# Rescheduling the attention-A aux-bank steps with their vector-engine side work, and adding filler matmuls around the main loops

A Trainium2 kernel in raw Bass, reviewed for correctness before it was run.

## The reference

~~~python
import numpy as np
import jax
import jax.numpy as jnp
def _softmax(x, axis=-1):
    return jax.nn.softmax(x, axis=axis)
def _gelu(x):
    return jax.nn.gelu(x, approximate=True)
def _silu(x):
    return jax.nn.silu(x)
def _sigmoid(x):
    return jax.nn.sigmoid(x)
def _layernorm(x, axis=-1, eps=1e-05):
    m = jnp.mean(x, axis=axis, keepdims=True)
    v = jnp.var(x, axis=axis, keepdims=True)
    return (x - m) / jnp.sqrt(v + eps)
def _scatter_add(tgt, idx, src, axis=0):
    return tgt.at[idx].add(src)
def _segment_sum(src, seg, n):
    return jax.ops.segment_sum(src, seg, n)
kernel_name = 'mk_hybrid_d1_jaxref_r8_16ada8'
def setup_inputs(seed: int=0):
    np.random.seed(seed)
    _w = jnp.asarray
    def _L0_attn_a_setup():
        import jax, jax.numpy as jnp
        import numpy as np
        D_MODEL = 128
        N_HEADS = 16
        HEAD_DIM = D_MODEL // N_HEADS
        D_LATENT = 32
        LAMBDA_DECAY = 0.01
        TIME_STEP = 0.01
        CLAMP = 10000.0
        def _reference_tuple_inner(x, Wq, Wk, Wv, Wo, W_down_kv, W_up_k, W_up_v):
            B, S, _ = x.shape
            q = x @ Wq
            k = x @ Wk
            v = x @ Wv
            latent_kv = (k + v) @ W_down_kv
            k_rec = latent_kv @ W_up_k
            v_rec = latent_kv @ W_up_v
            def heads(t):
                return t.reshape(B, S, N_HEADS, HEAD_DIM).transpose(0, 2, 1, 3)
            qh, kh, vh = (heads(q), heads(k_rec), heads(v_rec))
            scale = 1.0 / (jnp.sqrt(jnp.float32(D_MODEL)) + 1e-08)
            scores = jnp.einsum('bhqd,bhkd->bhqk', qh, kh) * scale
            scores = jnp.clip(jnp.nan_to_num(scores, nan=-1000000000.0), -CLAMP, CLAMP)
            idx = jnp.arange(S, dtype=jnp.float32)
            decay = jnp.exp(-LAMBDA_DECAY * TIME_STEP * jnp.abs(idx[:, None] - idx[None, :]))
            scores = scores * decay[None, None, :, :]
            scores = jnp.clip(jnp.nan_to_num(scores, nan=-1000000000.0), -CLAMP, CLAMP)
            attn = jax.nn.softmax(scores, axis=-1)
            out = jnp.einsum('bhqk,bhkd->bhqd', attn, vh)
            out = out.transpose(0, 2, 1, 3).reshape(B, S, D_MODEL)
            return (out @ Wo, latent_kv)
        key = jax.random.key(seed)
        ks = jax.random.split(key, 8)
        B, S = (2, 256)
        def w(k, i, o):
            return jax.random.normal(k, (i, o), dtype=jnp.float32) * 0.02
        return {'x': jax.random.normal(ks[0], (B, S, D_MODEL), dtype=jnp.float32), 'Wq': w(ks[1], D_MODEL, D_MODEL), 'Wk': w(ks[2], D_MODEL, D_MODEL), 'Wv': w(ks[3], D_MODEL, D_MODEL), 'Wo': w(ks[4], D_MODEL, D_MODEL), 'W_down_kv': w(ks[5], D_MODEL, D_LATENT), 'W_up_k': w(ks[6], D_LATENT, D_MODEL), 'W_up_v': w(ks[7], D_LATENT, D_MODEL)}
    _L0_attn_a_in = _L0_attn_a_setup()
    def _L0_attn_b_setup():
        import jax, jax.numpy as jnp
        import numpy as np
        B, S, D = (2, 256, 128)
        H = 16
        HD = D // H
        THETA = 1000.0
        SCALE = 0.02
        def _rope(t, cos, sin):
            even = t[..., ::2]
            odd = t[..., 1::2]
            return jnp.concatenate([even * cos - odd * sin, odd * cos + even * sin], axis=-1)
        key = jax.random.key(seed)
        k0, k1, k2, k3, k4 = jax.random.split(key, 5)
        x = jax.random.normal(k0, (B, S, D), dtype=jnp.float32)
        wq = SCALE * jax.random.normal(k1, (D, D), dtype=jnp.float32)
        wk = SCALE * jax.random.normal(k2, (D, HD), dtype=jnp.float32)
        wv = SCALE * jax.random.normal(k3, (D, HD), dtype=jnp.float32)
        wo = SCALE * jax.random.normal(k4, (D, D), dtype=jnp.float32)
        return {'x': x, 'wq': wq, 'wk': wk, 'wv': wv, 'wo': wo}
    _L0_attn_b_in = _L0_attn_b_setup()
    def _L0_ffn_setup():
        import jax, jax.numpy as jnp
        import numpy as np
        DIM = 128
        def _reference_tuple_inner(x, W_r, W_k, W_v, mu_r, mu_k):
            B, T, C = x.shape
            x_prev = jnp.concatenate([jnp.zeros((B, 1, C), x.dtype), x[:, :-1, :]], axis=1)
            xr = mu_r * x + (1.0 - mu_r) * x_prev
            xk = mu_k * x + (1.0 - mu_k) * x_prev
            r = jax.nn.sigmoid(jnp.einsum('btc,dc->btd', xr, W_r))
            k = jnp.einsum('btc,dc->btd', xk, W_k)
            k_act = jnp.square(jax.nn.relu(k))
            out = r * jnp.einsum('btc,dc->btd', k_act, W_v)
            new_state = x[:, -1, :]
            return (out, new_state)
        key = jax.random.key(seed)
        ks = jax.random.split(key, 6)
        B, T, C = (8, 256, DIM)
        x = jax.random.normal(ks[0], (B, T, C), dtype=jnp.float32)
        s = 1.0 / np.sqrt(C)
        W_r = jax.random.uniform(ks[1], (C, C), jnp.float32, -s, s)
        W_k = jax.random.uniform(ks[2], (C, C), jnp.float32, -s, s)
        W_v = jax.random.uniform(ks[3], (C, C), jnp.float32, -s, s)
        mu_r = jax.random.uniform(ks[4], (C,), jnp.float32)
        mu_k = jax.random.uniform(ks[5], (C,), jnp.float32)
        return {'x': x, 'W_r': W_r, 'W_k': W_k, 'W_v': W_v, 'mu_r': mu_r, 'mu_k': mu_k}
    _L0_ffn_in = _L0_ffn_setup()
    _d = {'L0_attn_a_x': _L0_attn_a_in['x'], 'L0_attn_a_Wq': _L0_attn_a_in['Wq'], 'L0_attn_a_Wk': _L0_attn_a_in['Wk'], 'L0_attn_a_Wv': _L0_attn_a_in['Wv'], 'L0_attn_a_Wo': _L0_attn_a_in['Wo'], 'L0_attn_a_W_down_kv': _L0_attn_a_in['W_down_kv'], 'L0_attn_a_W_up_k': _L0_attn_a_in['W_up_k'], 'L0_attn_a_W_up_v': _L0_attn_a_in['W_up_v'], 'L0_attn_b_wq': _L0_attn_b_in['wq'], 'L0_attn_b_wk': _L0_attn_b_in['wk'], 'L0_attn_b_wv': _L0_attn_b_in['wv'], 'L0_attn_b_wo': _L0_attn_b_in['wo'], 'L0_ffn_W_r': _L0_ffn_in['W_r'], 'L0_ffn_W_k': _L0_ffn_in['W_k'], 'L0_ffn_W_v': _L0_ffn_in['W_v'], 'L0_ffn_mu_r': _L0_ffn_in['mu_r'], 'L0_ffn_mu_k': _L0_ffn_in['mu_k']}
    _x0 = _d['L0_attn_a_x']
    _d['L0_attn_a_x'] = jax.random.normal(jax.random.fold_in(jax.random.key(seed), 1), (8, 512, 128), dtype=_x0.dtype)
    del _x0
    return _d
def reference(L0_attn_a_x, L0_attn_a_Wq, L0_attn_a_Wk, L0_attn_a_Wv, L0_attn_a_Wo, L0_attn_a_W_down_kv, L0_attn_a_W_up_k, L0_attn_a_W_up_v, L0_attn_b_wq, L0_attn_b_wk, L0_attn_b_wv, L0_attn_b_wo, L0_ffn_W_r, L0_ffn_W_k, L0_ffn_W_v, L0_ffn_mu_r, L0_ffn_mu_k):
    def _L0_attn_a_ref(x, Wq, Wk, Wv, Wo, W_down_kv, W_up_k, W_up_v):
        import jax, jax.numpy as jnp
        import numpy as np
        D_MODEL = 128
        N_HEADS = 16
        HEAD_DIM = D_MODEL // N_HEADS
        D_LATENT = 32
        LAMBDA_DECAY = 0.01
        TIME_STEP = 0.01
        CLAMP = 10000.0
        def _reference_tuple_inner(x, Wq, Wk, Wv, Wo, W_down_kv, W_up_k, W_up_v):
            B, S, _ = x.shape
            q = x @ Wq
            k = x @ Wk
            v = x @ Wv
            latent_kv = (k + v) @ W_down_kv
            k_rec = latent_kv @ W_up_k
            v_rec = latent_kv @ W_up_v
            def heads(t):
                return t.reshape(B, S, N_HEADS, HEAD_DIM).transpose(0, 2, 1, 3)
            qh, kh, vh = (heads(q), heads(k_rec), heads(v_rec))
            scale = 1.0 / (jnp.sqrt(jnp.float32(D_MODEL)) + 1e-08)
            scores = jnp.einsum('bhqd,bhkd->bhqk', qh, kh) * scale
            scores = jnp.clip(jnp.nan_to_num(scores, nan=-1000000000.0), -CLAMP, CLAMP)
            idx = jnp.arange(S, dtype=jnp.float32)
            decay = jnp.exp(-LAMBDA_DECAY * TIME_STEP * jnp.abs(idx[:, None] - idx[None, :]))
            scores = scores * decay[None, None, :, :]
            scores = jnp.clip(jnp.nan_to_num(scores, nan=-1000000000.0), -CLAMP, CLAMP)
            attn = jax.nn.softmax(scores, axis=-1)
            out = jnp.einsum('bhqk,bhkd->bhqd', attn, vh)
            out = out.transpose(0, 2, 1, 3).reshape(B, S, D_MODEL)
            return (out @ Wo, latent_kv)
        return _reference_tuple_inner(x, Wq, Wk, Wv, Wo, W_down_kv, W_up_k, W_up_v)[0]
    def _L0_attn_b_ref(x, wq, wk, wv, wo):
        import jax, jax.numpy as jnp
        import numpy as np
        B, S, D = (2, 256, 128)
        H = 16
        HD = D // H
        THETA = 1000.0
        SCALE = 0.02
        def _rope(t, cos, sin):
            even = t[..., ::2]
            odd = t[..., 1::2]
            return jnp.concatenate([even * cos - odd * sin, odd * cos + even * sin], axis=-1)
        b, s, d = x.shape
        freqs = 1.0 / THETA ** (jnp.arange(0, HD, 2, dtype=jnp.float32) / HD)
        ang = jnp.arange(s, dtype=jnp.float32)[:, None] * freqs[None, :]
        cos, sin = (jnp.cos(ang), jnp.sin(ang))
        q = (x @ wq.T).reshape(b, s, H, HD).transpose(0, 2, 1, 3)
        k = x @ wk
        v = x @ wv
        q = _rope(q, cos[None, None], sin[None, None])
        k = _rope(k, cos[None], sin[None])
        scores = jnp.einsum('bhqd,bkd->bhqk', q, k) / np.float32(np.sqrt(HD))
        causal = jnp.triu(jnp.ones((s, s), dtype=bool), 1)
        scores = jnp.where(causal[None, None], -jnp.inf, scores)
        w = jax.nn.softmax(scores, axis=-1)
        out = jnp.einsum('bhqk,bkd->bhqd', w, v)
        out = out.transpose(0, 2, 1, 3).reshape(b, s, d)
        return out @ wo.T
    def _L0_ffn_ref(x, W_r, W_k, W_v, mu_r, mu_k):
        import jax, jax.numpy as jnp
        import numpy as np
        DIM = 128
        def _reference_tuple_inner(x, W_r, W_k, W_v, mu_r, mu_k):
            B, T, C = x.shape
            x_prev = jnp.concatenate([jnp.zeros((B, 1, C), x.dtype), x[:, :-1, :]], axis=1)
            xr = mu_r * x + (1.0 - mu_r) * x_prev
            xk = mu_k * x + (1.0 - mu_k) * x_prev
            r = jax.nn.sigmoid(jnp.einsum('btc,dc->btd', xr, W_r))
            k = jnp.einsum('btc,dc->btd', xk, W_k)
            k_act = jnp.square(jax.nn.relu(k))
            out = r * jnp.einsum('btc,dc->btd', k_act, W_v)
            new_state = x[:, -1, :]
            return (out, new_state)
        return _reference_tuple_inner(x, W_r, W_k, W_v, mu_r, mu_k)[0]
    x = L0_attn_a_x
    x = x + _L0_attn_a_ref(_layernorm(x, axis=-1), L0_attn_a_Wq, L0_attn_a_Wk, L0_attn_a_Wv, L0_attn_a_Wo, L0_attn_a_W_down_kv, L0_attn_a_W_up_k, L0_attn_a_W_up_v)
    x = x + _L0_ffn_ref(_layernorm(x, axis=-1), L0_ffn_W_r, L0_ffn_W_k, L0_ffn_W_v, L0_ffn_mu_r, L0_ffn_mu_k)
    x = x + _L0_attn_b_ref(_layernorm(x, axis=-1), L0_attn_b_wq, L0_attn_b_wk, L0_attn_b_wv, L0_attn_b_wo)
    x = x + _L0_ffn_ref(_layernorm(x, axis=-1), L0_ffn_W_r, L0_ffn_W_k, L0_ffn_W_v, L0_ffn_mu_r, L0_ffn_mu_k)
    return x
_drawn_inputs = setup_inputs
def setup_inputs(seed=0):
    import zlib
    import numpy as np
    out = dict(_drawn_inputs(seed))
    spreads = {}
    factors = {'L0_attn_a_Wq': 8.0,
     'L0_attn_a_Wk': 8.0,
     'L0_attn_a_Wv': 8.0,
     'L0_attn_a_Wo': 8.0,
     'L0_attn_a_W_down_kv': 8.0,
     'L0_attn_a_W_up_k': 8.0,
     'L0_attn_a_W_up_v': 8.0,
     'L0_attn_b_wq': 8.0,
     'L0_attn_b_wk': 8.0,
     'L0_attn_b_wv': 8.0,
     'L0_attn_b_wo': 8.0,
     'L0_ffn_mu_r': 12.088}
    for name, (base, spread) in spreads.items():
        noise = np.random.default_rng([zlib.crc32(name.encode()), seed]).standard_normal(out[name].shape)
        drawn = base * np.exp(spread * noise) if base else spread * noise
        out[name] = jnp.asarray(drawn.astype(out[name].dtype))
    for name, factor in factors.items():
        out[name] = (out[name] * factor).astype(out[name].dtype)
    return out
~~~

## The kernel before

This version passed the check below.

Parts that the change does not touch are left out, as marked.

~~~python
import numpy as np
import concourse.bass as bass
import concourse.mybir as mybir
from contextlib import ExitStack
F32 = mybir.dt.float32
BF16 = mybir.dt.bfloat16
I32 = mybir.dt.int32
ALU = mybir.AluOpType
ACT = mybir.ActivationFunctionType
AX = mybir.AxisListType
P = 128
B, S = 8, 512
TILES = S // P
H, HD = 16, 8
LAT = 32
HALF = H // 2
GROUPS = 4
CLAMP = 10000.0
EPS = 1e-5
DECAY = 0.01 * 0.01
LIMIT = 60.0
SCALE_A = float(np.float32(1.0) / (np.sqrt(np.float32(P)) + np.float32(1e-8)))
SCALE_B = float(np.float32(1.0) / np.float32(np.sqrt(HD)))
Q_PARTS = (0, 0, 0, 1, 1, 2)
K_PARTS = (0, 1, 2, 0, 1, 0)
TERMS = len(Q_PARTS)
STACK = 72
QM, QP, KP, KM = range(4)
PARTS_OF = {QM: Q_PARTS, QP: Q_PARTS, KP: K_PARTS, KM: K_PARTS}
UP_K, UP_V = 0, 1
PACK_FIRST = [("identity", P), ("wk_a", P), ("wv_a", P), ("w_down", LAT), ("wq_a", P)]
PACK_FOLD = [("fold_down", S), ("fold_up", S)]
PACK_REST = [("wo_a", P), ("wq_b", P), ("wq_b_swapped", P), ("wk_b", P), ("wk_b_swapped", P), ("wv_b", HD),
             ("wo_b", P), ("w_r", P), ("w_k", P), ("w_v", P), ("mu_r", 1), ("mu_k", 1),
             ("diag_decay", P), ("diag_causal", P), ("head_mask", H), ("rope_cos", S), ("rope_sin", S)]
PACKS = {"first": PACK_FIRST, "fold": PACK_FOLD, "rest": PACK_REST}
class Job:
    def __init__(self, kind, it, step, first):
        self.kind, self.it, self.step, self.first = kind, it, step, first
        self.chunks = 32 if kind == "A" else 24
    def at(self, per, base):
        fixed = self.first * per + base
        return fixed if self.it is None else self.it * (self.step * per) + fixed
    def n(self, more=0):
        return self.at(1, (0 if self.kind == "A" else B) + more)
    def burst(self, more=0):
        return self.at(8, (0 if self.kind == "A" else 8 * B) + more)
    def chunk(self, more=0):
        return self.at(self.chunks, (0 if self.kind == "A" else 32 * B) + more)
    def aux(self, more=0):
        return self.at(AUX_PER_JOB[self.kind], AUX_BASE[self.kind] + more)
    @property
    def known(self):
        return self.first + (0 if self.kind == "A" else B)
    def slot_of(self, c):
        return (self.first * self.chunks + (0 if self.kind == "A" else 32 * B) + c) % 3
def pre_kind(n):
    return None if n == 2 * B - 1 else "A" if n < B - 1 else "B"
def aux_steps(n):
    nxt = pre_kind(n)
    if nxt == "A":
        steps = [(0, "a", "norms"), (0, "b", "pre_xt"), (1, "a", "q"), (1, "b", "k"), (3, "b", "v"), (7, "a", "o_first")]
        post = [(2, "a", "o_second"), (2, "b", "o_t"), (3, "a", "wo"), (4, "b", "post_xt"),
                (5, "b", "ffn_k"), (6, "a", "ffn_r"), (6, "b", "ffn_v")]
    else:
        steps = [(0, "a", "norms"), (7, "b", "o_first")]
        post = [(2, "a", "o_second"), (2, "b", "o_t"), (3, "b", "wo"), (5, "a", "post_xt"),
                (6, "a", "ffn_k"), (6, "b", "ffn_r"), (7, "a", "ffn_v")]
    if nxt == "B":
        steps += [(0, "b", "pre_xt"), (1, "a", "k"), (1, "b", "k_swapped"), (3, "a", "q"), (4, "a", "q_swapped"),
                  (4, "b", "v")]
    return sorted(steps + (post if n else []))
AUX_PROLOGUE = ["w_sum_t", "w_lat_t", "pre_xt", "q", "w_kk", "w_vv", "k", "v"]
AUX_TAIL = ["o_second", "o_t", "wo", "post_xt", "ffn_k", "ffn_r", "ffn_v"]
def aux_before(n):
    return len(AUX_PROLOGUE) + sum(len(aux_steps(m)) for m in range(n))
GENERAL_SEMS = """x_loaded tables_loaded stats_done parts_done squares_done var_sum_done var_done rstd_done normed_done
    xt_done xt_copied proj_done rot_step proj_copied head_picked scores_done w_step weighted sum_step max_done
    exp_done pt_done pt_copied o_done o_scaled ot_done ot_copied wo_done x_done mix_step mixed k_done relu_done
    k_acted ffn_done gate_done gated_done stored""".split()
AUX_PER_JOB = {"A": len(aux_steps(1)), "B": len(aux_steps(B + 1))}
AUX_BASE = {"A": aux_before(1) - AUX_PER_JOB["A"], "B": aux_before(B)}
def aux_index(job, name):
    k = [s[2] for s in aux_steps(job.known)].index(name)
    return aux_before(0) + k if job.known == 0 else job.aux(k)
def build(nc, dram, out):
    with ExitStack() as ctx:
        def sb(name, shape, dt=F32):
            return ctx.enter_context(nc.sbuf_tensor(name, shape, dt))
        def sem(name):
            return ctx.enter_context(nc.semaphore(name))
        X = sb("residual", [P, B, TILES, P])
        packs, w = {}, {}
        for pack, members in PACKS.items():
            packs[pack] = sb("pack_" + pack, [P, sum(c for _, c in members)])
            at = 0
            for name, cols in members:
                w[name] = packs[pack][:, at:at + cols]
                at += cols
        w_up = sb("w_up", [LAT, 2, P])
# ... lines 101 to 109 left out
        ln_names = "mean_sum mean_dif m2_sum mean dif_sq var_p var_eps rstd".split()
        ln = {side: {n: sb(f"{side}_{n}", [P, TILES]) for n in ln_names} for side in ("pre", "post")}
        for side in ("pre", "post"):
            ln[side]["stats"] = sb(side + "_stats", [P, TILES, 6])
            ln[side]["normed"] = sb(side + "_normed", [P, TILES, P])
# ... lines 115 to 119 left out
        squares = sb("squares", [P, 2, S], BF16)
        norms = sb("norms", [64, 2 * B])
        v_stage = sb("v_stage", [P, TILES, P])
        v_heads = sb("v_heads", [P, 2, TILES, HALF, 32])
# ... lines 124 to 126 left out
        o_tok = sb("o_tok", [P, TILES, P])
        o_t = sb("o_t", [P, S])
        part_r, part_k, mix_r, mix_k, relu_k, act_k, gate, gated = [
            sb(n, [P, S]) for n in "part_r part_k mix_r mix_k relu_k act_k gate gated".split()]
# ... lines 131 to 133 left out
        psum = ctx.enter_context(nc.psum_tensor("scores", [P, 3 * 1024], F32))
        slots = [psum[:, 1024 * i:1024 * (i + 1)] for i in range(3)]
        o_bank = ctx.enter_context(nc.psum_tensor("o_bank", [P, S], F32))
        aux = ctx.enter_context(nc.psum_tensor("aux_bank", [P, S], F32))
# ... lines 138 to 148 left out
        o_copied = sem("o_copied")
        roped = {QM: sem("roped_q"), KP: sem("roped_k")}
        part_step = [sem(f"part_step_{v}") for v in range(4)]
        parts_done = [sem(f"parts_done_{v}") for v in range(4)]
        stacked = [[sem(f"stacked_{v}_{half}") for half in range(2)] for v in range(4)]
        squared = sem("squared")
        stacks_zeroed = [sem("stacks_zeroed_0"), sem("stacks_zeroed_1")]
        v_placed = [sem("v_placed_0"), sem("v_placed_1")]
        lns = {side: {n: sem(f"{side}_{n}_done") for n in ("stats", "parts", "squares", "var_sum", "var", "rstd", "normed")}
               for side in ("pre", "post")}
        inv_done = sem("inv_done")
        prev_scaled_k, prev_scaled_r, mixed_k, mixed_r = sem("prev_scaled_k"), sem("prev_scaled_r"), sem("mixed_k"), sem("mixed_r")
# ... lines 161 to 198 left out
        ATT = {0: 0, 2: 1}
        FFN = {1: 0, 3: 1}
        ident = w["identity"]
        g = {"decay": probs[:, 0, :, 0:S], "causal": probs[:, 0, :, S:2 * S]}
        stats, normed, xt = ln["pre"]["stats"], ln["pre"]["normed"], ln["post"]["xt"]
        mean_sum, mean_dif, m2_sum, mean, dif_sq, var_p, var_eps, rstd = [ln["pre"][n] for n in ln_names]
        q_t, k_t, rot, q_head = folded
# ... lines 206 to 241 left out
        def general_pe(pe):
            def transposed(n):
                pe.wait_ge(s["normed_done"], n)
                for t in range(TILES):
                    last = pe.transpose(ps_t[:, t * P:(t + 1) * P], normed[:, t, :], ident)
                last.then_inc(s["xt_done"], 1)
            for phase in range(4):
                with pe.Fori(0, B) as b:
# ... lines 250 to 294 left out
                    else:
                        nf = b + (FFN[phase] * B + 1)
                        pe.wait_ge(s["mixed"], nf)
                        pe.matmul(ps_k, w["w_k"], mix_k[:], start=True, stop=True).then_inc(s["k_done"], 1)
                        for t in range(TILES):
                            pe.matmul(ps_q[:, t * P:(t + 1) * P], mix_r[:, t * P:(t + 1) * P], w["w_r"],
# ... lines 301 to 306 left out
        def general_dve(dve):
            dve.wait_ge(s["tables_loaded"], 32)
            dve.wait_ge(s["x_loaded"], 16)
            for phase in range(4):
                with dve.Fori(0, B) as b:
# ... lines 312 to 337 left out
                    if phase in ATT:
# ... lines 339 to 390 left out
                        dve.wait_ge(s["ot_done"], na)
                        dve.tensor_copy(o_t[:], ps_t).then_inc(s["ot_copied"], 1)
                        dve.wait_ge(s["wo_done"], na)
                        dve.tensor_tensor(X[:, b, :, :].rearrange("p t d -> p (t d)"), ps_v,
# ... lines 395 to 417 left out
        def _(sp):
# ... lines 419 to 427 left out
            def stack_half(kind, half, count):
                for v in (QM, KP, QP, KM) if kind == "A" else (KP, QM):
                    for term, part in enumerate(PARTS_OF[v]):
# ... lines 431 to 439 left out
                        else:
                            dst, src = stacks[v][rows, half, :, :], parts[v][64 * half:64 * half + 64, part, :]
                        sp.dma_start(dst, src).then_inc(stacked[v][half], 16)
            def job_dmas(job):
                if job.known:
# ... lines 445 to 457 left out
            loops(sp, job_dmas)
            sp.wait_ge(aux_emptied, copied(Job("B", None, 1, B - 1), "norms"))
            sp.dma_start(norm_rows[0:1, 0, :], norms[0:32, :]).then_inc(norms_moved, 16)
            sp.dma_start(norm_rows[0:1, 1, :], norms[32:64, :]).then_inc(norms_moved, 16)
            sp.wait_ge(x_done, 2 * B)
            store(sp, B - 1, stored)
            sp.wait_ge(stored, 16 * B)
            general(sp, general_sync)
        def split(eng, v, ready, count, rest_buf, before):
# ... lines 467 to 471 left out
            if not isinstance(count, int) or count > 1:
                for half in range(2):
                    eng.wait_ge(stacked[v][half], (count - 1) * (16 * TERMS))
            eng.wait_ge(*ready)
            rounded(dst[:, 0, :], src[:]).then_inc(part_step[v], 1)
# ... lines 477 to 485 left out
        def _(pool):
# ... lines 487 to 495 left out
            def square(kind, k_ready, norms_step):
# ... lines 497 to 500 left out
                pool.tensor_tensor(squares[:, 0, :], q[:], q[:], ALU.mult)
                pool.tensor_tensor(squares[:, 1, :], folded[KP][:], folded[KP][:], ALU.mult).then_inc(squared, 1)
            def act_square(relu_copied):
                pool.wait_ge(aux_emptied, relu_copied)
# ... lines 505 to 509 left out
            def pool_job(job):
# ... lines 511 to 520 left out
                elif nxt == "B":
                    rope_add(KP, copied(job, "k_swapped"))
                    split(pool, KP, (roped[KP], roped_count), job.n(2), rest[1],
                          (KM, B) if n == B - 1 else (KP, job.n(1)))
                    root("post", job.n())
                    rope_add(QM, copied(job, "q_swapped"))
                    split(pool, QM, (roped[QM], roped_count), job.n(2), rest[0],
                          (QP, B) if n == B - 1 else (QM, job.n(1)))
                else:
                    root("post", job.n())
                if n:
                    act_square(copied(job, "ffn_k"))
                if nxt:
                    root("pre", job.n(3))
                if nxt == "B":
                    square(nxt, (roped[KP], roped_count), aux_index(job, "norms"))
            root("pre", 1)
            for v in (QP, KM):
# ... lines 539 to 542 left out
            k_ready = (aux_emptied, AUX_PROLOGUE.index("k") + 1)
            split(pool, KM, k_ready, 1, rest[1], (KP, 1))
            square("A", k_ready, None)
            root("pre", 2)
            loops(pool, pool_job)
            root("post", 2 * B)
            act_square(tail_copied("ffn_k"))
            general(pool, general_pool)
        @block.scalar
        def _(act):
# ... lines 553 to 555 left out
            def step(name, index):
                dst = {"pre_xt": ln["pre"]["xt"][:, 1:1 + S], "post_xt": ln["post"]["xt"][:, 1:1 + S],
                       "o_t": o_t[:], "ffn_r": gate[:]}.get(name)
                if dst is not None:
                    act.wait_ge(aux_filled, index + 1)
                    fn, scale = (ACT.Tanh, 0.5) if name == "ffn_r" else (ACT.Copy, 1.0)
                    act.activation(dst, aux[:], fn, scale=scale).then_inc(aux_emptied, 1)
            def act_job(job):
                scale = SCALE_A if job.kind == "A" else SCALE_B
                steps = aux_steps(job.known)
                def exps(u, chunks):
                    for c in chunks:
                        k = chunk_in_job(job.kind, u, c)
                        slot = slots[job.slot_of(k)]
                        act.wait_ge(diag_done, job.chunk(k + 1))
                        if job.kind == "A":
# ... lines 572 to 578 left out
                def steps_at(u, where):
                    for su, place, name in steps:
                        if (su, place) == (u, where):
                            step(name, aux_index(job, name))
                for u in range(8):
# ... lines 584 to 588 left out
                    exps(u, first[ahead:])
                    if u == 0 and job.known:
                        copy_o(1, job.burst())
                    if u == 4:
                        copy_o(0, job.burst(4))
                    exps(u, second)
            step("pre_xt", AUX_PROLOGUE.index("pre_xt"))
            loops(act, act_job)
            copy_o(1, 16 * B)
# ... lines 598 to 601 left out
        def _(pe):
            ident = w["identity"]
            def claim(index):
                if not isinstance(index, int) or index > 0:
                    pe.wait_ge(aux_emptied, index)
            def tiles_of(fn):
                for t in range(TILES):
                    last = fn(t, slice(t * P, (t + 1) * P))
                last.then_inc(aux_filled, 1)
            def step(name, kind, index, pre, post, o_count):
                claim(index)
                if name in ("pre_xt", "post_xt"):
                    side, count = ("pre", pre) if name == "pre_xt" else ("post", post)
                    pe.wait_ge(lns[side]["normed"], count)
                    tiles_of(lambda t, c: pe.transpose(aux[:, c], ln[side]["normed"][:, t, :], ident))
                elif name in ("q", "k", "q_swapped", "k_swapped"):
                    weight = {"qA": w["wq_a"], "kA": w_kk[:], "qB": w["wq_b"], "kB": w["wk_b"],
                              "q_swappedB": w["wq_b_swapped"], "k_swappedB": w["wk_b_swapped"]}[name + kind]
                    pe.matmul(aux[:], weight, ln["pre"]["xt"][:, 1:1 + S], start=True, stop=True).then_inc(aux_filled, 1)
                elif name == "v":
                    wv, nv = (w_vv[:], P) if kind == "A" else (w["wv_b"], HD)
                    tiles_of(lambda t, c: pe.matmul(aux[:, t * P:t * P + nv], ln["pre"]["xt"][:, 1 + t * P:1 + (t + 1) * P],
                                                    wv, start=True, stop=True))
                elif name == "norms":
                    pe.wait_ge(squared, o_count)
                    pe.matmul(aux[0:32, :], norm_sum[:], squares[:, 0, :], start=True, stop=True)
                    pe.matmul(aux[32:64, :], norm_sum[:], squares[:, 1, :], start=True, stop=True).then_inc(aux_filled, 1)
                elif name in ("o_first", "o_second"):
                    half = int(name == "o_second")
                    pe.wait_ge(o_copied, o_count)
                    tiles_of(lambda t, c: pe.transpose(aux[:, c], o_raw[:, half, c], ident))
                elif name == "o_t":
                    tiles_of(lambda t, c: pe.transpose(aux[:, c], o_tok[:, t, :], ident))
                elif name == "wo":
                    tiles_of(lambda t, c: pe.matmul(aux[:, c], o_t[:, c], w["wo_a" if kind == "A" else "wo_b"],
                                                    start=True, stop=True))
                elif name == "ffn_k":
                    pe.wait_ge(mixed_k, post)
                    pe.matmul(aux[:], w["w_k"], mix_k[:], start=True, stop=True).then_inc(aux_filled, 1)
                elif name == "ffn_r":
                    pe.wait_ge(mixed_r, post)
                    tiles_of(lambda t, c: pe.matmul(aux[:, c], mix_r[:, c], w["w_r"], start=True, stop=True))
                elif name == "ffn_v":
                    pe.wait_ge(k_acted, post)
                    tiles_of(lambda t, c: pe.matmul(aux[:, c], act_k[:, c], w["w_v"], start=True, stop=True))
            def scores(job, u, c):
                half, second = u // 4, u // 2 % 2
                k = chunk_in_job(job.kind, u, c)
                slot = slots[job.slot_of(k)]
                if k or job.known:
                    if job.known or k >= 3:
                        pe.wait_ge(exp_done, job.chunk(k - 2))
                if c == 0 and u % 4 == 0:
                    for v in (QM, KP, QP, KM) if job.kind == "A" else (QM, KP):
                        pe.wait_ge(stacked[v][half], job.n(1) * (16 * TERMS))
                if job.kind == "A":
                    head = 2 * c + second
                    for i in range(2):
# ... lines 660 to 662 left out
                        if kt:
                            last = pe.matmul(bank[:, 0:edge], stacks[KM][:, half, head, keys],
                                             stacks[QP][:, half, head, 0:edge], start=True, stop=True)
                        last = pe.matmul(bank[:, edge:S], stacks[KP][:, half, head, keys],
                                         stacks[QM][:, half, head, edge:S], start=True, stop=True)
                else:
                    if u % 2 == 0:
# ... lines 670 to 673 left out
                    for kt, head, col in rows:
                        last = pe.matmul(slot[:, col:col + S - kt * P], stacks[KP][:, half, 0, kt * P:(kt + 1) * P],
                                         stacks[QM][:, half, head, kt * P:S], start=True, stop=True)
                last.then_inc(scores_done, 1)
            def products(kind, u, exp_count, job_count):
                half, second, pair = u // 4, u // 2 % 2, u % 2
                pe.wait_ge(exp_done, exp_count)
                if u % 4 == 0:
                    pe.wait_ge(v_placed[half], job_count)
                    if half or not isinstance(job_count, int) or job_count > 1:
                        pe.wait_ge(o_copied, job_count * 2 - 2 + half)
                for i in range(2):
                    kt = 2 * pair + i
                    q0, col = (0, i * S) if kind == "A" else (kt * P, i * (2 * P if pair else S))
                    for g in range(GROUPS):
                        last = pe.matmul(o_bank[32 * g:32 * g + 32, q0:S], v_heads[:, half, kt, 2 * g + second, :],
                                         probs[:, u % 2, g, col:col + S - q0],
                                         start=(u % 4 == 0 and i == 0), stop=(u % 4 == 3 and i == 1))
                last.then_inc(products_done, 1)
            def pe_job(job):
                steps = aux_steps(job.known)
                def aux_at(u, place):
                    for su, sp_, name in steps:
                        if (su, sp_) == (u, place):
                            kind = pre_kind(job.known) if name in ("q", "k", "v", "q_swapped", "k_swapped") else \
                                "A" if job.known <= B else "B"
                            o_count = {"norms": job.n(1), "o_first": job.at(2, (0 if job.kind == "A" else 2 * B) + 1),
                                       "o_second": job.at(2, 0 if job.kind == "A" else 2 * B)}.get(name)
                            step(name, kind, aux_index(job, name), job.n(2), job.n(), o_count)
                for u in range(8):
                    first, second = slot_groups(job.kind, u)
                    aux_at(u, "a")
                    for c in first:
                        scores(job, u, c)
                    aux_at(u, "b")
                    if u:
                        products(job.kind, u - 1, job.chunk(chunk_in_job(job.kind, u, 0)), job.n(1))
                    elif job.known:
                        products("A" if job.known <= B else "B", 7, job.chunk(), job.n())
                    for c in second:
                        scores(job, u, c)
            pe.wait_ge(loaded["first"], 16)
            pe.wait_ge(w_summed, 1)
            pe.transpose(aux[:, 0:P], w_sum[:], ident).then_inc(aux_filled, 1)
            claim(1)
            pe.matmul(aux[0:LAT, 0:P], w["w_down"], w_sum_t[:], start=True, stop=True).then_inc(aux_filled, 1)
            for k, name in enumerate(AUX_PROLOGUE):
                if name in ("pre_xt", "q", "k", "v"):
                    step(name, "A", k, 1, None, None)
                elif name in ("w_kk", "w_vv"):
                    claim(k)
                    pe.wait_ge(up_loaded, 16)
                    pe.matmul(aux[:, 0:P], w_lat_t[:], w_up[:, UP_K if name == "w_kk" else UP_V, :],
                              start=True, stop=True).then_inc(aux_filled, 1)
            pe.wait_ge(tables_loaded, 16)
            pe.wait_ge(loaded["rest"], 16)
            loops(pe, pe_job)
            products("B", 7, 56 * B, 2 * B)
            for k, name in enumerate(AUX_TAIL):
                step(name, "B", aux_before(2 * B) + k, None, 2 * B, 4 * B)
            general(pe, general_pe)
        def flat_ap(tensor, offset, *dims):
            width = int(np.prod(tensor.shape[1:]))
            return bass.AP(tensor, offset, [[width, P], *[list(d) for d in dims]])
        def table_ap(name, *repeats):
            at = 0
            for member, cols in PACK_REST:
                if member == name:
                    break
                at += cols
            return flat_ap(packs["rest"], at, *[(0, r) for r in repeats], (1, P))
        @block.vector
        def _(dve):
            def filled(index):
                dve.wait_ge(aux_filled, index + 1)
            def diagonal(job, u, c):
                k = chunk_in_job(job.kind, u, c)
                at = 1024 * job.slot_of(k)
                if job.kind == "A":
                    blocks = flat_ap(psum, at + 256 * (u % 2), (S + P, 2), (1, P))
                    table, op = table_ap("diag_decay", 2), ALU.mult
                elif u % 2 == 0:
                    blocks = flat_ap(psum, at, (S, 2), (1, P))
                    table, op = table_ap("diag_causal", 2), ALU.min
                else:
                    blocks = flat_ap(psum, at, (S, 2), (2 * P, 2), (1, P))
                    table, op = table_ap("diag_causal", 2, 2), ALU.min
                dve.wait_ge(scores_done, job.chunk(k + 1))
                dve.tensor_tensor(blocks, blocks, table, op).then_inc(diag_done, 1)
            def ln_stats(side, b, count):
                t_, s_ = ln[side], lns[side]
                for t in range(TILES):
                    last = dve.bn_stats(t_["stats"][:, t, :], X[:, b, t, :])
                last.then_inc(s_["stats"], 1)
                even, odd = t_["stats"][:, :, 1], t_["stats"][:, :, 4]
                dve.wait_ge(s_["stats"], count)
# ... lines 770 to 845 left out
            def mix(which, xt_copied, count):
# ... lines 847 to 849 left out
                dve.wait_ge(aux_emptied, xt_copied)
                dve.tensor_scalar(part[:], ln["post"]["xt"][:, 0:S], rest_of, None, ALU.mult).then_inc(scaled, 1)
                dve.wait_ge(scaled, count)
                dve.scalar_tensor_tensor(dst[:], ln["post"]["xt"][:, 1:1 + S], w[mu], part[:], ALU.mult, ALU.add)\
                   .then_inc(signal, 1)
            def relu(index):
                filled(index)
                dve.tensor_scalar(relu_k[:], aux[:], 0.0, None, ALU.max).then_inc(aux_emptied, 1)
            def add_ffn(b, index):
                filled(index)
                dve.scalar_tensor_tensor(gated[:], gate[:], 1.0, aux[:], ALU.add, ALU.mult).then_inc(aux_emptied, 1)
                dve.wait_ge(aux_emptied, index + 1)
                dve.scalar_tensor_tensor(xb(b), gated[:], 0.5, xb(b), ALU.mult, ALU.add).then_inc(x_done, 1)
            def side_work(job, u, place):
                n, nxt, idx = job.known, pre_kind(job.known), lambda name: aux_index(job, name)
                prev_b = job.at(1, -1) if n != B else B - 1
                later_b = (n + 2) % B if job.it is None else job.at(1, 2) % B
                at = (u, place)
                if at == (0, "early"):
                    filled(idx("norms"))
                    dve.reduce_max(norms[:, bass.ds(job.n(), 1)], aux[0:64, :], AX.X).then_inc(aux_emptied, 1)
                if at == (1, "late"):
                    if nxt == "A":
                        fold((KP, KM), idx("k"), job.n(2))
                    if nxt == "B":
                        rope_sin(KP, idx("k_swapped"), n == B - 1)
                    staged = AUX_PROLOGUE.index("v") + 1 if n == 0 else copied_before(job, "v")
                    place_v(job.kind, 1, staged, job.burst())
                if at == (2, "early") and n:
                    normalise_o(1, idx("o_second"), job.n() * 2)
                if at == (6, "late") and nxt:
                    place_v(nxt, 0, copied(job, "v"), job.burst(4))
                if at == ((6, "mid") if nxt == "A" else (6, "late")) and nxt:
                    if n > 1:
                        dve.wait_ge(x_done, job.n(-1))
                    ln_stats("pre", later_b, job.n(3))
                if nxt == "A":
                    if at == (1, "early"):
                        fold((QM, QP), idx("q"), job.n(2))
                    if at == (2, "late"):
                        split(dve, KP, (aux_emptied, copied(job, "k")), job.n(2), rest[1], (KM, job.n(1)))
                    if at == (3, "early") and n:
                        add_attention(prev_b, idx("wo"))
                    if at == (3, "late"):
                        if n:
                            ln_stats("post", prev_b, job.n())
                        stage_v("A", idx("v"), job.n(2))
                    if at == (4, "mid") and n:
                        ln_normalise("post", prev_b, job.n())
                    if at == (4, "late") and n:
                        mix(0, copied(job, "post_xt"), job.n())
                    if at == (7, "late"):
                        ln_normalise("pre", later_b, job.n(3))
                    if at == (7, "early"):
                        normalise_o(0, idx("o_first"), job.n() * 2 + 1)
                    if at == (5, "late") and n:
                        mix(1, copied(job, "post_xt"), job.n())
                        relu(idx("ffn_k"))
                    if at == (6, "late") and n:
                        add_ffn(prev_b, idx("ffn_v"))
                    return
                if nxt and at == (1, "early"):
                    rope_cos(KP, idx("k"), job.n(2))
                if nxt and at == (3, "early"):
                    rope_cos(QM, idx("q"), job.n(2))
                if at == (3, "late"):
                    add_attention(prev_b, idx("wo"))
                    ln_stats("post", prev_b, job.n())
                if nxt and at == (4, "early"):
                    rope_sin(QM, idx("q_swapped"), n == B - 1)
                if at == (4, "late"):
                    if nxt:
                        stage_v("B", idx("v"), job.n(2))
                    ln_normalise("post", prev_b, job.n())
                if at == (5, "mid"):
                    mix(0, copied(job, "post_xt"), job.n())
                if at == (5, "late"):
                    mix(1, copied(job, "post_xt"), job.n())
                if at == (6, "early"):
                    relu(idx("ffn_k"))
                if at == (7, "late"):
                    normalise_o(0, idx("o_first"), job.n() * 2 + 1)
                    if nxt:
                        ln_normalise("pre", later_b, job.n(3))
                if at == (7, "early"):
                    add_ffn(prev_b, idx("ffn_v"))
            def copied_before(job, name):
                n = job.known - 1
                k = [s[2] for s in aux_steps(n)].index(name)
                back = len(aux_steps(n)) - k
                return aux_before(job.known) - back + 1 if job.it is None else job.aux(1 - back)
            def dve_job(job):
                for u in range(8):
                    first, second = slot_groups(job.kind, u)
                    side_work(job, u, "early")
                    for c in first[:-1]:
                        diagonal(job, u, c)
                    side_work(job, u, "mid")
                    diagonal(job, u, first[-1])
                    side_work(job, u, "late")
                    for c in second:
                        diagonal(job, u, c)
            dve.memset(ln["post"]["xt"][:, 0:1], 0.0).then_inc(dve_consts, 1)
            dve.memset(v_heads[:], 0.0).then_inc(dve_consts, 1)
            dve.wait_ge(dve_consts, 2)
            for second in range(2):
                dve.memset(v_heads[:, :, :, second::2, 2 * HD + second:2 * HD + second + 1], 1.0).then_inc(dve_consts, 1)
            dve.wait_ge(loaded["first"], 16)
            dve.tensor_tensor(w_sum[:], w["wk_a"], w["wv_a"], ALU.add).then_inc(w_summed, 1)
            dve.wait_ge(x_first, 16)
            ln_stats("pre", 0, 1)
            def copy_out(name, dst, src):
                filled(AUX_PROLOGUE.index(name))
# ... lines 963 to 969 left out
            copy_out("w_vv", w_vv[:], aux[:, 0:P])
            fold((KP, KM), AUX_PROLOGUE.index("k"), 1)
            k_ready = (aux_emptied, AUX_PROLOGUE.index("k") + 1)
            split(dve, KP, k_ready, 1, rest[1], None)
            dve.wait_ge(dve_consts, 4)
            stage_v("A", AUX_PROLOGUE.index("v"), 1)
# ... lines 976 to 979 left out
            dve.wait_ge(x_rest, 16)
            ln_stats("pre", 1, 2)
            dve.wait_ge(mu_ready, 2)
            for v in range(4):
# ... lines 984 to 987 left out
            at = {name: aux_before(2 * B) + k for k, name in enumerate(AUX_TAIL)}
            normalise_o(1, at["o_second"], 4 * B)
            add_attention(b, at["wo"])
            ln_stats("post", b, 2 * B)
            ln_normalise("post", b, 2 * B)
            mix(0, at["post_xt"] + 1, 2 * B)
            mix(1, at["post_xt"] + 1, 2 * B)
            relu(at["ffn_k"])
            for kind, scale in ((0, SCALE_A), (1, SCALE_B)):
                dve.memset(norm_rows[0:1, 2, :].rearrange("p (r k b) -> p r k b", k=2, b=B)[:, :, kind, :],
# ... lines 998 to 1008 left out
            dve.tensor_copy(flag[:], flag_f[:]).then_inc(flag_done, 1)
            add_ffn(b, at["ffn_v"])
            general(dve, general_dve)
def tables():
# ... lines 1013 to 1024 left out
    return {
# ... lines 1026 to 1032 left out
        "fold_down": np.tile(np.exp(-DECAY * along), (P, 1)).astype(np.float32),
        "fold_up": np.tile(np.exp(DECAY * along), (P, 1)).astype(np.float32),
# ... lines 1035 to 1040 left out
def kernel(**inputs):
# ... lines 1042 to 1066 left out
    dram = {k: nc.dram_tensor(k + "_dram", v.shape, mybir.dt.from_np(v.dtype), kind="ExternalInput").ap()
            for k, v in fed.items()}
    out = nc.dram_tensor("out_0_dram", (B, S, P), F32, kind="ExternalOutput").ap()
# ... lines 1070 to 1073 left out
~~~

## The change

The jobs whose successor is also an A job move their aux-bank steps: the value projection and the post-attention FFN chain run later, and the first output transpose runs earlier, close to the layout the other jobs already use. The vector engine's side work moves to matching places, and the other jobs do both token mixes together. Short runs of identity matmuls into an idle score slot keep the PE clock warm through the prologue, before the first scores, and between the tail steps, without changing any result.

~~~diff
--- before.py
+++ after.py
@@ -58,11 +58,11 @@
     return None if n == 2 * B - 1 else "A" if n < B - 1 else "B"
 def aux_steps(n):
     nxt = pre_kind(n)
     if nxt == "A":
-        steps = [(0, "a", "norms"), (0, "b", "pre_xt"), (1, "a", "q"), (1, "b", "k"), (3, "b", "v"), (7, "a", "o_first")]
-        post = [(2, "a", "o_second"), (2, "b", "o_t"), (3, "a", "wo"), (4, "b", "post_xt"),
-                (5, "b", "ffn_k"), (6, "a", "ffn_r"), (6, "b", "ffn_v")]
+        steps = [(0, "a", "norms"), (0, "b", "pre_xt"), (1, "a", "q"), (1, "b", "k"), (4, "a", "v"), (5, "b", "o_first")]
+        post = [(2, "a", "o_second"), (2, "b", "o_t"), (3, "a", "wo"), (5, "a", "post_xt"),
+                (6, "a", "ffn_k"), (6, "b", "ffn_r"), (7, "a", "ffn_v")]
     else:
         steps = [(0, "a", "norms"), (7, "b", "o_first")]
         post = [(2, "a", "o_second"), (2, "b", "o_t"), (3, "b", "wo"), (5, "a", "post_xt"),
                 (6, "a", "ffn_k"), (6, "b", "ffn_r"), (7, "a", "ffn_v")]
@@ -711,14 +711,19 @@
                     elif job.known:
                         products("A" if job.known <= B else "B", 7, job.chunk(), job.n())
                     for c in second:
                         scores(job, u, c)
+            def keep_warm(count):
+                for _ in range(count):
+                    pe.matmul(slots[2][:, 0:P], ident, ident, start=True, stop=True)
             pe.wait_ge(loaded["first"], 16)
             pe.wait_ge(w_summed, 1)
             pe.transpose(aux[:, 0:P], w_sum[:], ident).then_inc(aux_filled, 1)
             claim(1)
             pe.matmul(aux[0:LAT, 0:P], w["w_down"], w_sum_t[:], start=True, stop=True).then_inc(aux_filled, 1)
             for k, name in enumerate(AUX_PROLOGUE):
+                if k > 2:
+                    keep_warm(4)
                 if name in ("pre_xt", "q", "k", "v"):
                     step(name, "A", k, 1, None, None)
                 elif name in ("w_kk", "w_vv"):
                     claim(k)
@@ -726,11 +731,14 @@
                     pe.matmul(aux[:, 0:P], w_lat_t[:], w_up[:, UP_K if name == "w_kk" else UP_V, :],
                               start=True, stop=True).then_inc(aux_filled, 1)
             pe.wait_ge(tables_loaded, 16)
             pe.wait_ge(loaded["rest"], 16)
+            pe.wait_ge(stacked[KP][0], 16 * TERMS)
+            keep_warm(16)
             loops(pe, pe_job)
             products("B", 7, 56 * B, 2 * B)
             for k, name in enumerate(AUX_TAIL):
+                keep_warm((2, 2, 3, 20, 4, 4, 0)[k])
                 step(name, "B", aux_before(2 * B) + k, None, 2 * B, 4 * B)
             general(pe, general_pe)
         def flat_ap(tensor, offset, *dims):
             width = int(np.prod(tensor.shape[1:]))
@@ -889,24 +897,25 @@
                     if at == (2, "late"):
                         split(dve, KP, (aux_emptied, copied(job, "k")), job.n(2), rest[1], (KM, job.n(1)))
                     if at == (3, "early") and n:
                         add_attention(prev_b, idx("wo"))
-                    if at == (3, "late"):
-                        if n:
-                            ln_stats("post", prev_b, job.n())
+                    if at == (3, "late") and n:
+                        ln_stats("post", prev_b, job.n())
+                    if at == (4, "late"):
                         stage_v("A", idx("v"), job.n(2))
                     if at == (4, "mid") and n:
                         ln_normalise("post", prev_b, job.n())
-                    if at == (4, "late") and n:
+                    if at == (5, "mid") and n:
                         mix(0, copied(job, "post_xt"), job.n())
                     if at == (7, "late"):
                         ln_normalise("pre", later_b, job.n(3))
-                    if at == (7, "early"):
+                    if at == (5, "late"):
                         normalise_o(0, idx("o_first"), job.n() * 2 + 1)
                     if at == (5, "late") and n:
                         mix(1, copied(job, "post_xt"), job.n())
+                    if at == (6, "early") and n:
                         relu(idx("ffn_k"))
-                    if at == (6, "late") and n:
+                    if at == (7, "early") and n:
                         add_ffn(prev_b, idx("ffn_v"))
                     return
                 if nxt and at == (1, "early"):
                     rope_cos(KP, idx("k"), job.n(2))
@@ -920,11 +929,10 @@
                 if at == (4, "late"):
                     if nxt:
                         stage_v("B", idx("v"), job.n(2))
                     ln_normalise("post", prev_b, job.n())
-                if at == (5, "mid"):
+                if at == (5, "late"):
                     mix(0, copied(job, "post_xt"), job.n())
-                if at == (5, "late"):
                     mix(1, copied(job, "post_xt"), job.n())
                 if at == (6, "early"):
                     relu(idx("ffn_k"))
                 if at == (7, "late"):
~~~

## The check

The check is the build for the chip, then a run in the instruction-level simulator with its race detector on. The run must end, and the outputs must be finite and agree with the reference within bounds. The ways it can end:

A. it passes
B. a data race: two accesses to the same memory (SBUF, PSUM or DRAM) that nothing orders, a PSUM bank conflict among them
C. a semaphore race: a wait that different increments can meet, or an increment or clear that is not ordered with a wait and can change what the wait sees
D. deadlock or hang: instructions wait on each other for ever, whether the build finds the cycle, the simulator stops, or the run times out
E. NaN or inf turns up in an output or on the way
F. wrong values: finite, but they differ from the reference by more than the check allows
G. a read of memory that was never written or still holds another tile's data, or an access out of bounds
H. the build refuses the kernel: no space, an operand or instruction that the hardware rules do not allow, or a check of the builder such as low-precision accumulation
I. the chip stops the program with an error

## The review, before the run

**Aux order, A successor.** `sorted(steps + post)` now gives norms, pre_xt, q, k, o_second, o_t, wo, v, post_xt, o_first, ffn_k, ffn_r, ffn_v.
- There are still 13 steps, and 6 for job 0, so `AUX_PER_JOB` and `AUX_BASE` keep their values.
- Waits come from `aux_index`, so they follow the list.
- In `copied_before`, v stays at index 7 of 13 (4 of 6 in job 0), so `back` is still 6 or 2.

**Consumers against that order.** DVE empties wo at (3, early), v at (4, late), o_first at (5, late), ffn_k at (6, early) and ffn_v at (7, early). ACT empties post_xt and ffn_r. Both agree with PE's fill order, so `claim` and `filled` still serialise the bank.

**Deadlock, place by place.**
- PE (4,a) v needs wo emptied at (3, early), which is earlier.
- PE (5,a) post_xt needs v emptied at DVE (4, late). That follows the u=4 first-group diagonals, whose scores PE has issued, and `ln_normalise("post")` at (4, mid).
- PE (5,b) o_first needs post_xt emptied by ACT, and `o_copied` ≥ 2n+1. `copy_o(0, job.burst(4))` supplies the count at u=4, after `products` of u=3, which PE issued at u=4. The following `products` of u=4 waits for the same count.
- DVE (5, mid) `mix(0)` needs only ACT's post_xt. Job 7, also kind A, used this pairing before the change.
- PE (6,a) ffn_k needs o_first emptied at DVE (5, late) and `mix(0)` done.
- PE (6,b) needs `relu` at (6, early). PE (7,a) needs ACT's ffn_r and Pool's `k_acted`. Pool's `root("pre", ...)` follows `act_square`, and its consumer is at (7, late). No cycle appears.

**Buffer reuse.**
- `o_tok` half 0 is rewritten at (5, late), after PE's o_t read at (2,b); `filled(o_first)` orders them.
- `o_raw` half 0 is read at (5,b) and next written at u=4 of the following job, behind `products_done`.
- `v_stage` is rewritten at (4, late), after `place_v` half 1 at (1, late) and before half 0 at (6, late).
- `gate`, `relu_k`, `mix_k`, `mix_r` and post `xt` are protected by the same aux chain.
- `normalise_o` keeps its sequence 2n, 2n+1.
- `ln_stats("pre")` at (6, mid) waits for `x_done` ≥ n-1, already true before job n's `add_ffn`.
- Job 0 needs v and o_first, and both calls are unconditional; `mix`, `relu` and `add_ffn` keep `and n`.

**B-side change.** `mix(0)` moves from (5, mid) to (5, late), still before PE's (6,a) ffn_k.

**Filler matmuls.** `keep_warm` writes `slots[2][:, 0:P]` with `start=True, stop=True`, reading only `ident`, which is behind `loaded["first"]`.
- In the prologue no visible engine touches the score slots. Chunk 2 later overwrites slot 2 from PE itself, and DVE waits on `scores_done`.
- In the tail, `products("B", 7, 56 * B, 2 * B)` first waits for `exp_done` ≥ 448 = 8·32 + 8·24. Every exp read, and the diagonal before it, is finished, so there is no bank collision of the kind the Trainium skill's "PSUM — Partial Sum Buffer" page describes.
- The accumulating group is in `o_bank`, another bank, so clearing bits in slot 2 cannot touch it.
- The tail tuple has seven entries for seven names.

**New wait.** `stacked[KP][0]` ≥ 96 is six DMAs of 16, and `scores` of job 0 already waits for it. It now precedes PE's norms step. The visible count-1 folds and the KP split sit in the DVE prologue and need from PE only its prologue steps. Count-2 DMAs cannot precede it.

**Numerics.** Arithmetic and operands are unchanged; only order moves.

**Least trust:** the `stacked[KP][0]` wait ahead of norms, because the SP prologue and some first-job splits are in omitted lines. After it, ACT's exact placement of `steps_at`, though existing jobs already exercise the same places.

Chances: A 88%, B 4%, C 1%, D 4%, E 0.5%, F 1%, G 0.5%, H 0.5%, I 0.5%.
Forecast: A

## The result

The version passed the check.

## Which parts matter

Each of these was run through the same check:

- the change without its part at lines 62 to 64 (from `steps = [(0, "a", "norms"), (0, "b", "pre_xt"), (1, "a", "q"), (1, "b"`) of the kernel before: deadlocked ("DeadlockException: Deadlock detected! / simulate(): machine quiescent with 64 timeline(s) still parked — deadlock: /   core 0 I-1214: parked on SemWait { wait: SyncWait { sync_type: semaphore, id: 112, ant_name: Some("diag_done"), wait_mode: sem_ge_imm, wait_value: Some(24), wait_reg: None }, receive_overhead_ns: 8 }")
- the change without its part at lines 730 to 733 (from `loops(pe, pe_job)`) of the kernel before: passed the check

## Why

The version passed. What carries it is that the PE's list and the vector engine's calls were moved together.

**First output transpose.** The changed list fills `o_first` at (5, "b"), and the vector engine now takes it at `if at == (5, "late"):`. Just before `aux_at(u, "b")`, the PE issues only the first-group scores of u=5. These need diagonals that come before (5, "late"). The fill also waits for `o_copied`, which ACT raises from `copy_o(0, job.burst(4))` at u=4, after the products of u=3. So nothing the fill needs stands behind the vector engine's wait.

**What the run without lines 62 to 64 decides.** That run keeps the old list, with `(7, "a", "o_first")`, under the new vector code, and it deadlocks. In code order:
- The vector engine reaches (5, "late"), and `normalise_o(0, idx("o_first"), ...)` stands before its second-group diagonals of u=5.
- The PE's `o_first` stands at the start of u=7, after all scores of u=6.

The printed wait is `diag_done` for 24. In the lines shown only ACT waits there, on `job.chunk(k + 1)`. For the first job this gives k=23, and with 32 chunks over 8 values of u that is the last chunk of u=5. ACT cannot finish exp 23. The PE then parks inside u=6, because score chunk 26 needs `exp_done` ≥ 24. So it never reaches `o_first`. ACT waits for the vector engine, the vector engine for the PE, and the PE for ACT. The message names one waiter; the other two are inferred, and the bodies of `normalise_o`, `chunk_in_job` and `slot_groups` are left out.

**The rest of the chain.** The new fill order wo, v, post_xt, o_first, ffn_k, ffn_r, ffn_v meets its consumers at (3, "early"), (4, "late"), ACT, (5, "late"), (6, "early"), ACT and (7, "early"). The opposite slip would be to leave `normalise_o` at (7, "early"). Then `relu` at (6, "early") would wait for an ffn_k that `claim` holds until `o_first` is emptied. That was not run.

**Counts.** `aux_index` and `copied_before` derive the loop jobs' waits from the list. Its length stays 13, or 6 in job 0, so the bases do not move.

**Filler matmuls.** `keep_warm` writes `slots[2][:, 0:P]` from the PE alone. Before the loops, chunk 2 overwrites that slot later from the same engine; the vector engine's diagonal waits on `scores_done` and ACT's exp on `diag_done`. In the tail, `products("B", 7, 56 * B, 2 * B)` first waits for `exp_done` ≥ 448, which is every chunk, so the loops' diagonals and exps on the slot are over. Fillers moved ahead of that call could meet a diagonal or exp still using slot 2; not run.

**What the second run decides.** Without the part at lines 730 to 733, which holds the `stacked[KP][0]` wait, `keep_warm(16)` and the tail fillers, the kernel still passes. That part is therefore neither needed nor harmful for this check.

**Not settled.** The prologue fillers and the later `mix(0)` in the other jobs were not left out separately. No timing is shown, so whether the fillers keep the clock up is open.

## On a chip

The pass does not show that the filler matmuls hold the PE clock at its full rate: the Trainium skill's "TensorE: Matmul & The Clock Gate" page describes a free-running activity window, and no timing was shown. Nothing shown includes a run on a chip.

## The review in hindsight

The forecast was right. The deciding step was pairing every fill with its consumer: "DVE empties wo at (3, early), v at (4, late), o_first at (5, late), ffn_k at (6, early) and ffn_v at (7, early)", followed by the check that `o_first` at (5, "b") needs `post_xt` emptied by ACT and `o_copied` from u=4. The run with the old list confirms that this pairing matters, since separating the two sides hangs the kernel.

The review put its least trust on the `stacked[KP][0]` wait, because neighbouring lines are left out. That doubt was fair, but the runs did not bear it out. The kernel passes both with that wait and without its part. The pair that the deadlocked run points to is `o_first`: the old list's (7, "a") against the new (5, "late") is enough to stop the machine. The review argued that the new pair is safe but did not single it out.

## What to carry to other kernels

When steps on a shared single-bank pipeline move, list the producer's new order beside every consumer's new place and check that no fill needs anything that stands behind its consumer's wait. Here the new consumer places with the old producer list deadlocked, although the full change passed. For filler matmuls that write an idle PSUM slot, find the wait that proves that the last read or write of the same bank by another engine has finished, and check that no accumulation group is open in that bank.
